# A change to a kernel

A Trainium2 kernel in raw Bass. Each change is traced through the code before it is run; then its result is given, and at the end why.

## The inputs

The reference program's inputs, by name, type and shape:

~~~text
L0_attn_x: float32 [8, 1024, 256]
L0_attn_Wa: float32 [256, 16]
L0_attn_ba: float32 [16]
L0_attn_We: float32 [256, 16]
L0_attn_be: float32 [16]
L0_attn_Wi: float32 [256, 256]
L0_attn_Wo: float32 [256, 256]
L0_attn_Wv: float32 [256, 256]
L0_attn_Wout: float32 [256, 256]
L0_attn_chi: float32 [16]
L0_attn_beta_p: float32 [16]
L0_attn_iv_p: float32 [16]
L0_attn_ov_p: float32 [16]
L0_ffn_wqkv: float32 [2, 256, 1536]
L0_ffn_q_scale: float32 [2, 64]
L0_ffn_k_scale: float32 [2, 64]
L0_ffn_wo: float32 [2, 512, 256]
L0_ffn_ln_g: float32 [2, 256]
L0_ffn_ln_b: float32 [2, 256]
L0_ffn_w1: float32 [2, 256, 1364]
L0_ffn_b1: float32 [2, 1364]
L0_ffn_w2: float32 [2, 682, 256]
L0_ffn_b2: float32 [2, 256]
L0_c: float32 [8, 256]
L0_wmod: float32 [256, 1536]
~~~

## The kernel

This version passes the check below. Parts that the changes do not touch are left out, as marked.

~~~python
from contextlib import ExitStack
import numpy as np
import concourse.bass as bass
from concourse import mybir
F32 = mybir.dt.float32
BF16 = mybir.dt.bfloat16
ALU = mybir.AluOpType
ACT = mybir.ActivationFunctionType
AX = mybir.AxisListType
P = 128
B, T, D = 8, 1024, 256
NT = T // P
DC = D // P
HALF = 512
NH = T // HALF
H, DH = 16, 16
G = 4
NG = H // G
PART = 3
PAIRS_Q = (0, 0, 0, 1, 1, 2)
PAIRS_K = (0, 1, 2, 0, 1, 0)
KS = DH * len(PAIRS_Q)
NU = NG * NH
# ... lines 24 to 35 stand in the diff
INNER = LH * LD
HID = 682
FC = -(-HID // P)
FR = HID - (FC - 1) * P
# ... lines 40 to 42 left out
SET_SILU, SET_ANGLE, SET_MOD, SET_ALL, ID_ALL = 3, 7, 23, 37, 7
def build(nc, x, Wa, ba, We, be, Wi, Wo, Wv, Wout, Wout_sw, head_vec, sgn, wqkv, q_scale, k_scale,
# ... lines 45 to 48 left out
    parts_d = nc.dram_tensor("parts_d", (2, PART, D, T), BF16, kind="Internal").ap()
    ctx = ExitStack()
    with ctx:
        def sem(name):
            return ctx.enter_context(nc.semaphore(name))
        def res(name, shape, dt=F32):
            return ctx.enter_context(nc.sbuf_tensor(name, shape, dt))
# ... lines 56 to 63 left out
        wqkv_sb = res("wqkv_sb", [P, LAYERS, DC, 3 * INNER])
        wo_sb = res("wo_sb", [P, LAYERS, INNER // P, D])
        w1_sb = res("w1_sb", [P, LAYERS, DC, 2 * HID])
        w2_sb = res("w2_sb", [P, LAYERS, FC, D])
        b1_sb = res("b1_sb", [P, LAYERS, 2, FC])
# ... lines 69 to 105 stand in the diff
            mr = tmp("mr", [P, TU])
            m3 = tmp("m3", [P, PART, TU], BF16)
            mrow = tmp("mrow", [PART * TU, 2, P], BF16)
# ... lines 109 to 114 stand in the diff
            S = [dict(
                u0=tmp(f"u0_s{s}", [P, D]),
                u=tmp(f"u_s{s}", [P, D]),
                mask=tmp(f"mask_s{s}", [P, 2 * P]),
                x1n=tmp(f"x1n_s{s}", [P, 6]),
                uT=tmp(f"uT_s{s}", [P, LAYERS, 2 * P + 4]),
# ... lines 121 to 140 left out
                o=tmp(f"o_s{s}", [P, D]),
            ) | {"bk": 4 * s} for s in range(2)]
        psum = ctx.enter_context(nc.psum_tensor("psum", [P, 8, HALF], F32))
# ... lines 144 to 149 stand in the diff
        s_set_pe = sem("s_set_pe")
        s_set_out = sem("s_set_out")
        s_x_in = sem("s_x_in")
# ... lines 153 to 158 stand in the diff
        s_hT = sem("s_hT")
        s_proj = sem("s_proj")
        s_part = sem("s_part")
# ... lines 162 to 167 left out
        s_stack_in = [sem(f"s_stack_in{k}") for k in range(2)]
# ... lines 169 to 174 left out
        s_vg = sem("s_vg")
# ... lines 176 to 181 left out
        s_conv = sem("s_conv")
# ... lines 183 to 186 left out
        s_xr_in = sem("s_xr_in")
# ... lines 188 to 192 left out
        for s in range(2):
            S[s].update({"s_" + n: sem(f"s{s}_{n}") for n in (
                "mask_in ln0_ag ln0_rs ln0 uT_ps carry uT qkv sq vev ssum "
                "rn rope kn qkT_ps qz kT s_ps sm exp rz pn pT_ps pT o_ps oT kvprev "
                "wo_ps u1 sh_ps sh ub ln_ag ln_rs hl hl_ps hlT g_ps gelu act w2_ps u2 "
                "oo out").split()})
        X, Y = S
# ... lines 200 to 229 stand in the diff
                load(wmod_sb[:], wmod.rearrange("(k p) n -> p k n", p=P))
                load(hv[:], head_vec)
                load(sgnc[:], sgn)
                load(wout_sb[:, 0], Wout.rearrange("(k p) n -> p k n", p=P))
                load(wout_sb[:, 1], Wout_sw.rearrange("(k p) n -> p k n", p=P))
                load(rope_sb[:], rope)
                for l in range(LAYERS):
                    for n, v in ((0, q_scale), (1, k_scale)):
                        load(scl[:, l, n, :], v[l].partition_broadcast(P))
                        load(scl[:, l, 2 + n, 0:LD // 2], v[l, LD // 2:LD].partition_broadcast(P))
                        load(scl[:, l, 2 + n, LD // 2:LD], v[l, 0:LD // 2].partition_broadcast(P))
                load(wi_sb[:, 0], Wi.rearrange("(k p) n -> p k n", p=P))
                load(wi_sb[:, 1], Wo.rearrange("(k p) n -> p k n", p=P))
                load(wvea[:, :, 0:D], Wv.rearrange("(k p) n -> p k n", p=P))
                load(wvea[:, :, D:D + H], We.rearrange("(k p) n -> p k n", p=P))
# ... lines 245 to 263 stand in the diff
            sp.wait_ge(s_set_dve, SET_ALL)
            sp.nop(nofuse=True)
            for l in range(LAYERS):
                sp.dma_start(tab_d.rearrange("t p (l n) -> l p t n", l=LAYERS)[l],
                             tabs[:, :, l].rearrange("p t a d -> p t (a d)")).then_inc(s_set_out, 16)
# ... lines 269 to 284 stand in the diff
                    sp.nop(nofuse=True)
                    qk, m, h = n // 4, (n // 2) % 2, n % 2
                    sp.dma_start(parts_d[qk, :, m * P:(m + 1) * P, h * HALF:(h + 1) * HALF]
# ... lines 288 to 291 left out
            def stacks(b, g, prev=True):
                if g > 1:
                    sp.wait_ge(s_st_ps, b * (NU * 16) + 32 * (g - 1))
                    sp.nop(nofuse=True)
                elif prev:
                    sp.wait_ge(s_st_ps, b * (NU * 16) + 32 * (g - 1))
# ... lines 298 to 309 stand in the diff
                for s in range(PART):
                    sp.dma_start(
                        stack[KS + s:KS + s + 1, (u // 2) % 2, 0, u % 2].rearrange("o h (a q) -> o (h a) q", q=P),
                        mrow[s * TU:(s + 1) * TU, u % 2, :]
                    ).then_inc(s_m_in[u % 2], 16)
            def x_in(b, prev=True):
# ... lines 316 to 322 stand in the diff
                sp.dma_start(x1_d.rearrange("b (t p) d -> p b t d", p=P)[:, bass.ds(b, 1)], xr[:].unsqueeze(1)).then_inc(s_x1_out, 16)
            def batch(b, more):
                for u in range(1, NU):
# ... lines 326 to 332 stand in the diff
                    stacks(b + 1, 0)
                    stacks(b + 1, 1)
                    maxima_in(b + 1, 0)
# ... lines 336 to 347 stand in the diff
            sp.wait_ge(s_x1_out, B * 16)
            sp.nop(nofuse=True)
            with sp.Fori(0, B // 2) as i:
# ... lines 351 to 353 left out
                for s in range(2):
                    sp.dma_start(modF[:, s].rearrange("p a d -> p (a d)"),
                                 md[bass.ds(i * (12 * D) + (6 * s + 3) * D, 3 * D)].partition_broadcast(P)).then_inc(s_xs0_in, 16)
                for lo, hi, done in ((0, 1, s_xs0_in), (1, NT, s_xs_in)):
                    for s in range(2):
                        sp.dma_start(xs[:, s, lo:hi].unsqueeze(1),
                                     x1_d.rearrange("b (t p) d -> p b t d", p=P)[:, bass.ds(i * 2 + s, 1), lo:hi]).then_inc(done, 16)
                sp.wait_ge(s_zero, i * 8 + 10)
                sp.nop(nofuse=True)
                def tables(t, it, wait):
# ... lines 364 to 367 left out
                    sp.dma_start(tab[:].rearrange("p l a d -> p (l a d)"),
                                 tab_d[bass.ds(t, 1)].rearrange("o p n -> p (o n)")).then_inc(s_tab_in, 16)
# ... lines 370 to 390 left out
                last = i * NT + (NT - 1)
                store(X, 0, NT - 1, last)
                store(Y, 1, NT - 1, last)
            for w in S:
                sp.wait_ge(w["s_out"], FREE + 16 * (B // 2) * NT)
                sp.nop(nofuse=True)
        @block.tensor
        def _(pe):
            pe.wait_ge(s_wts, 16 * loads[0])
            pe.wait_ge(s_id, ID_ALL)
            pe.wait_ge(s_set_dve, SET_SILU)
            for n in range(3):
                for k in range(DC):
                    mm = pe.matmul(psum[0:B, n, :], cT[:, k, :], wmod_sb[:, k, n * HALF:(n + 1) * HALF],
                                   start=(k == 0), stop=(k == DC - 1))
            mm.then_inc(s_set_pe, 1)
            pe.wait_ge(s_set_dve, SET_ALL)
            pe.wait_ge(s_ones, 3)
# ... lines 409 to 415 stand in the diff
                    pe.wait_ge(s_max, b * (NU * MU) + (c - 1))
                for t in range(4):
                    mm = pe.transpose(psum[:, 6 + c % 2, t * P:(t + 1) * P], hn[:, 4 * hf + t, k * P:(k + 1) * P], ident[:])
                mm.then_inc(s_hT_ps, 1)
            def project(b, n, k):
                qk, m, h = n // 4, (n // 2) % 2, n % 2
# ... lines 422 to 425 left out
                mm = pe.matmul(psum[:, 6 + n % 2, :], wi_sb[:, qk, k, m * P:(m + 1) * P],
                               hT[:, k, h * HALF:(h + 1) * HALF], start=(k == 0), stop=(k == DC - 1))
                if k == DC - 1:
                    mm.then_inc(s_proj, 1)
            def v_tile(b, t, prev):
# ... lines 431 to 435 left out
                for k in range(DC):
                    mm = pe.matmul(psum[:, t % 4, 0:D + NEA], hT[:, k, t * P:(t + 1) * P], wvea[:, k, :],
# ... lines 438 to 460 left out
            def st(b, e, pair):
# ... lines 462 to 466 left out
                for h in (2 * pair, 2 * pair + 1):
                    mm = pe.matmul(psum[:, h, :], stack[0:KS + PART, (u // 2) % 2, 1, kc // 4, h, (kc % 4) * P:(kc % 4 + 1) * P],
                                   stack[0:KS + PART, (u // 2) % 2, 0, u % 2, h, :], start=True, stop=True)
                mm.then_inc(s_st_ps, 1)
            def pv(b, e, pair):
                u, kc = e // NT, e % NT
                if pair == 0:
                    pe.wait_ge(s_exp, b * (NU * 16) + (2 * e + 2))
                    if kc == 0:
                        pe.wait_ge(s_vg, b * (NG * 2) + (u // 2 * 2 + 2))
                for h in (2 * pair, 2 * pair + 1):
                    mm = pe.matmul(psum[h * VW:(h + 1) * VW, 4 + u % 2, :], vg[:, (u // 2) % 2, kc, h, :],
                                   pr[:, e % 2, h, :], start=(kc == 0), stop=(kc == NT - 1))
                if pair == 1:
                    mm.then_inc(s_pv, 1)
            def result(b, u):
                pe.wait_ge(s_osb, b * NU + u + 1)
                for t in range(NT // NH):
                    mm = pe.transpose(psum[:, 4 + u % 2, t * P:(t + 1) * P], o_sb[:, t * P:(t + 1) * P], ident[:])
# ... lines 486 to 493 stand in the diff
            def out_tile(b, t):
                if t == 0:
                    for e in range(2):
                        pe.wait_ge(s_cvT[e], b * 2 + 2)
                    pe.wait_ge(s_wga, b + 1)
                if t >= 2:
                    pe.wait_ge(s_x1, FREE + b * NT + t - 1)
                for k in range(DC):
                    mm = pe.matmul(psum[:, 2 + t % 2, 0:D], cvT[:, k, t * P:(t + 1) * P], wga[:, k, :],
                                   start=(k == 0), stop=(k == DC - 1))
                mm.then_inc(s_att_ps, 1)
            def start(b, last=None):
                interleave(lambda q: score_job(b, q), lambda t: last is not None and out_tile(last, t),
                           lambda: maxima(b, 0))
                if last is not None:
                    pe.wait_ge(s_x1, FREE + last * NT + NT)
                st(b, 0, 0)
                st(b, 0, 1)
            def batch(b, more):
                for e in range(NU * NT):
# ... lines 514 to 516 left out
                    for k in range(4):
# ... lines 518 to 526 left out
                        if k < 2 and more and 2 <= ahead < 2 + BLOCKS:
                            project(b + 1, ahead - 2, k)
                        if k == 1 and kc == 2 and u > 0:
                            result(b, u - 1)
# ... lines 531 to 546 stand in the diff
                else:
                    for t in range(NT):
# ... lines 549 to 561 left out
            def w2_block(w, l, n):
                bk = w["bk"]
                hid = w["pT"][:].rearrange("p h k n -> p (h k) n")
                pe.wait_ge(w["s_act"], n * FC + FC)
                for cc in range(FC):
                    rows = P if cc < FC - 1 else FR
                    mm = pe.matmul(psum[:, bk, 0:D], hid[0:rows, cc, :], w2_sb[0:rows, l, cc, :],
                                   start=(cc == 0), stop=(cc == FC - 1))
                mm.then_inc(w["s_w2_ps"], 1)
            def blk(name, w, l, it, prev=True):
                n, bk = it * 2 + l, w["bk"]
# ... lines 573 to 575 left out
                elif name == "uT":
                    src = w["u0"] if l == 0 else w["u"]
                    if l == 0:
                        pe.wait_ge(w["s_ln0"], it * 3 + 3)
                    if l == 1 or prev:
                        pe.wait_ge(w["s_u2"], n)
# ... lines 582 to 596 stand in the diff
                    pe.wait_ge(w["s_kn"], n + 1)
                    for m in range(2 * INNER // P):
                        mm = pe.transpose(psum[:, bk + m // 4, (m % 4) * P:(m % 4 + 1) * P],
                                          qk[:, m * P:(m + 1) * P], ident[:])
                        if m % 4 == 3:
                            mm.then_inc(w["s_qkT_ps"], 1)
                elif name in ("s0", "s1", "s2", "s3"):
# ... lines 604 to 608 left out
                    for h in (2 * int(name[1]), 2 * int(name[1]) + 1):
                        mm = pe.matmul(psum[:, bk + h // 2, (h % 2) * 2 * P:(h % 2 + 1) * 2 * P], w["qz"][:, h, :],
                                       w["kT"][:, l, h // 2, :], start=True, stop=True)
                    mm.then_inc(w["s_s_ps"], 1)
                elif name == "p":
                    for h in range(LH):
                        if h % 2 == 0:
                            pe.wait_ge(w["s_pn"], n * 4 + (h // 2 + 1))
                        for kb in range(2):
                            mm = pe.transpose(psum[:, bk + h // 2, (2 * (h % 2) + kb) * P:(2 * (h % 2) + kb + 1) * P],
# ... lines 619 to 621 left out
                    for m in range(LH // 2):
                        pe.wait_ge(w["s_pT"], n * 4 + (m + 1))
                        for kb in range(2):
                            for h in (2 * m, 2 * m + 1):
                                mm = pe.matmul(psum[(h % 2) * LD:(h % 2 + 1) * LD, bk, m * P:(m + 1) * P],
# ... lines 627 to 629 left out
                elif name in ("woa", "wob"):
# ... lines 631 to 633 left out
                    for k in range(half_k) if name == "woa" else range(half_k, 2 * half_k):
                        mm = pe.matmul(psum[:, bk + 1, 0:D], w["oT"][:, k, :], wo_sb[:, l, k, :],
# ... lines 636 to 642 left out
                elif name == "h":
                    pe.wait_ge(w["s_hl"], n * 2 + 2)
                    for k in range(DC):
                        mm = pe.transpose(psum[:, bk, k * P:(k + 1) * P], w["hl"][:, k * P:(k + 1) * P], ident[:])
                    mm.then_inc(w["s_hl_ps"], 1)
                elif name in ("w1a", "w1b"):
                    if name == "w1a":
                        pe.wait_ge(w["s_hlT"], n * 2 + 2)
                    for m in range(2 * FC - 2) if name == "w1a" else range(2 * FC - 2, 2 * FC):
                        cc, rows = m % FC, P if m % FC < FC - 1 else FR
                        col = (HID if m < FC else 0) + cc * P
                        for k in range(DC):
                            mm = pe.matmul(psum[0:rows, bk + 1 + m // 4, (m % 4) * P:(m % 4 + 1) * P],
                                           w1_sb[:, l, k, col:col + rows], w["hlT"][:, k, :],
                                           start=(k == 0), stop=(k == DC - 1))
                        if m % 4 == 3:
                            mm.then_inc(w["s_g_ps"], 1)
                else:
# ... lines 661 to 666 stand in the diff
                with pe.Fori(1, NT) as t:
                    for l in range(LAYERS):
                        half(l, i * NT + t, blk)
                last = i * NT + (NT - 1)
                w2_block(X, 1, last * 2 + 1)
# ... lines 672 to 675 left out
        def _(act):
            act.wait_ge(s_wts, 16 * loads[0])
            act.activation(ce[:], cT[:], ACT.Exp, scale=-1.0).then_inc(s_set_act, 1)
            act.activation(he[:, 0:3], hv[:, 0:3], ACT.Exp, scale=-1.0).then_inc(s_set_act, 1)
            act.activation(he[:, 3], hv[:, 3], ACT.Tanh).then_inc(s_set_act, 1)
            act.wait_ge(s_set_dve, SET_ANGLE)
            act.activation(hc[:, 4], hc[:, 2], ACT.Sin).then_inc(s_set_act, 1)
            act.activation(hc[:, 5], hc[:, 3], ACT.Sin).then_inc(s_set_act, 1)
# ... lines 684 to 719 left out
            def blk(name, w, l, it):
# ... lines 721 to 758 left out
                elif name == "D":
                    gl = w["pT"][:].rearrange("p h k n -> p (h k) n")
                    for cc in range(FC):
                        rows = P if cc < FC - 1 else FR
                        if cc % 4 == 0:
                            act.wait_ge(w["s_g_ps"], n * 3 + (cc // 4 + 1))
                        act.activation(gl[0:rows, cc, :], psum[0:rows, bk + 1 + cc // 4, (cc % 4) * P:(cc % 4 + 1) * P],
                                       ACT.Gelu, bias=b1_sb[0:rows, l, 1, cc:cc + 1]).then_inc(w["s_gelu"], 1)
            def turn(l, it, prev=True):
# ... lines 768 to 776 left out
                if prev:
                    blk("D", Y, *before)
                blk("C", X, l, it)
                blk("A", Y, l, it)
                blk("H", X, l, it)
# ... lines 782 to 787 stand in the diff
                turn(1, i * NT)
                with act.Fori(1, NT) as t:
                    for l in range(LAYERS):
                        turn(l, i * NT + t)
                last = i * NT + (NT - 1)
                for name in "ECD":
                    blk(name, Y, 1, last)
        @block.vector
        def _(dve):
            chain = [0]
            def link(ins):
# ... lines 799 to 804 stand in the diff
            link(dve.reciprocal(ce[:], ce[:]))
            link(dve.tensor_tensor(cT[:], cT[:], ce[:], ALU.mult))
            assert chain[0] == SET_SILU
            dve.wait_ge(s_set_act, 3)
            link(dve.tensor_scalar(he[:, 0:3], he[:, 0:3], 1.0, None, ALU.add))
# ... lines 810 to 831 left out
            for k in range(DC):
                link(dve.tensor_scalar(wout_sb[:, 0, k], wout_sb[:, 0, k], hc[:, 5, k:k + 1], None, ALU.mult))
                link(dve.scalar_tensor_tensor(out=wfold[:, k], in0=wout_sb[:, 1, k], scalar=hc[:, 4, k:k + 1],
                                              in1=wout_sb[:, 0, k], op0=ALU.mult, op1=ALU.add))
            for l in range(LAYERS):
                for a in range(4):
# ... lines 838 to 852 stand in the diff
                dve.tensor_copy(hT[:, k, hf * HALF:(hf + 1) * HALF], psum[:, 6 + c % 2, :]).then_inc(s_hT, 1)
            def split_block(b, n):
                c0, ps = b * (4 * BLOCKS), psum[:, 6 + n % 2, :]
# ... lines 856 to 858 left out
                dve.wait_ge(s_part, c0 + (4 * n + 1))
                dve.tensor_tensor(rest[:, n % 2], ps, parts[:, n % 4, 0], ALU.subtract).then_inc(s_part, 1)
                dve.wait_ge(s_part, c0 + (4 * n + 2))
                dve.tensor_copy(parts[:, n % 4, 1], rest[:, n % 2]).then_inc(s_part, 1)
                dve.wait_ge(s_part, c0 + (4 * n + 3))
                dve.tensor_tensor(parts[:, n % 4, 2], rest[:, n % 2], parts[:, n % 4, 1], ALU.subtract).then_inc(s_part, 1)
            def logits(b, prev):
                if prev:
                    dve.wait_ge(s_conv, b * NU)
                    dve.wait_ge(s_vg, b * (2 * NG))
                for t in range(NT):
                    dve.wait_ge(s_v_ps, b * NT + t + 1)
                    dve.wait_ge(s_v, b * NT + t + 1)
                    dve.tensor_tensor(zt[:, t, :], psum[:, t % 4, D:D + NEA], bias_ea[:], ALU.add).then_inc(s_z, 1)
# ... lines 873 to 882 left out
            def split(b, u):
                c0 = b * (NU * 5)
                dve.wait_ge(s_max, b * (NU * MU) + (u * MU + MU))
                if u > 0:
                    dve.wait_ge(s_mT_ps, b * NU + u)
                dve.tensor_tensor(m2[:], mx[:, u % 2, :, 0], mx[:, u % 2, :, 1], ALU.max).then_inc(s_msplit, 1)
                dve.wait_ge(s_msplit, c0 + (u * 5 + 1))
                dve.tensor_copy(m3[:, 0], m2[:]).then_inc(s_msplit, 1)
                dve.wait_ge(s_msplit, c0 + (u * 5 + 2))
                dve.tensor_tensor(mr[:], m2[:], m3[:, 0], ALU.subtract).then_inc(s_msplit, 1)
                dve.wait_ge(s_msplit, c0 + (u * 5 + 3))
                dve.tensor_copy(m3[:, 1], mr[:]).then_inc(s_msplit, 1)
                dve.wait_ge(s_msplit, c0 + (u * 5 + 4))
                dve.tensor_tensor(m3[:, 2], mr[:], m3[:, 1], ALU.subtract).then_inc(s_msplit, 1)
            def rows(b, u):
                dve.wait_ge(s_mT_ps, b * NU + u + 1)
                dve.wait_ge(s_m_in[u % 2], FREE + b * (48 * NG) + 48 * (u // 2))
                dve.tensor_copy(mrow[:, u % 2, :], bank_bf16(4 + u % 2)[0:PART * TU, 0:P]).then_inc(s_mrow, 1)
            def normalise(b, u):
# ... lines 902 to 904 left out
                c0 = b * (NU * 3)
                if u > 0:
                    dve.wait_ge(s_conv, b * NU + u)
                dve.tensor_tensor(den[:], ov[:, :, :, DH + 1], zt[:, t0:t0 + nt, H + G * g:H + G * (g + 1)], ALU.mult).then_inc(s_den, 1)
                dve.wait_ge(s_den, c0 + (u * 3 + 1))
                dve.tensor_tensor(den[:], ov[:, :, :, DH], den[:], ALU.add).then_inc(s_den, 1)
                dve.wait_ge(s_den, c0 + (u * 3 + 2))
                dve.reciprocal(den[:], den[:]).then_inc(s_den, 1)
                dve.wait_ge(s_den, c0 + (u * 3 + 3))
                dve.tensor_tensor(cv[:, t0:t0 + nt, G * DH * g:G * DH * (g + 1)].rearrange("p t (h i) -> p t h i", i=DH),
                                  ov[:, :, :, 0:DH], den[:].unsqueeze(3).broadcast_to([P, nt, G, DH]), ALU.mult) \
                    .then_inc(s_conv, 1)
            def residual(b, t):
                if t == 0:
                    dve.wait_ge(s_xr_in, b * 16 + 16)
                dve.wait_ge(s_att_ps, b * NT + t + 1)
                dve.tensor_tensor(xr[:, t, :], psum[:, 2 + t % 2, 0:D], xr[:, t, :], ALU.add).then_inc(s_x1, 1)
            def start(b, last=None):
                def take(q):
# ... lines 924 to 930 stand in the diff
                    for k in range(4):
                        q = AHEAD + 4 * e + k
# ... lines 933 to 954 left out
                for c in (1, 3):
                    dve.wait_ge(s_cvT_ps, b * 4 + c + 1)
                    dve.tensor_copy(cvT[:, c % 2, (c // 2) * HALF:(c // 2 + 1) * HALF], psum[:, CV_BANKS[c], :]) \
                        .then_inc(s_cvT[1], 1)
                if more:
                    gates(b + 1)
                    start(b + 1, last=b)
# ... lines 962 to 970 stand in the diff
                split_block(0, n)
            logits(0, False)
            gates(0)
            start(0)
            with dve.Fori(0, B - 1) as b:
                batch(b, True)
            batch(B - 1, False)
            def ln0(w, s, t, it):
                x1 = xs[:, s, bass.ds(t, 1), :].rearrange("p o d -> p (o d)")
                dve.bn_stats(w["x1n"][:], x1).then_inc(w["s_ln0_ag"], 1)
                dve.wait_ge(w["s_ln0_ag"], it * 2 + 1)
                dve.nop(nofuse=True)
                dve.bn_aggr(w["mv0"][:], w["x1n"][:]).then_inc(w["s_ln0_ag"], 1)
            def ln0_end(w, s, t, it):
                x1 = xs[:, s, bass.ds(t, 1), :].rearrange("p o d -> p (o d)")
                dve.wait_ge(w["s_ln0_rs"], it * 2 + 2)
                dve.tensor_scalar(w["u0"][:], x1, w["mv0"][:, 0:1], w["rs0"][:], ALU.subtract, ALU.mult).then_inc(w["s_ln0"], 1)
                dve.wait_ge(w["s_ln0"], it * 3 + 1)
                dve.tensor_tensor(w["u0"][:], w["u0"][:], modF[:, s, 1], ALU.mult).then_inc(w["s_ln0"], 1)
                dve.wait_ge(w["s_ln0"], it * 3 + 2)
                dve.tensor_tensor(w["u0"][:], w["u0"][:], modF[:, s, 0], ALU.add).then_inc(w["s_ln0"], 1)
# ... lines 992 to 1002 left out
            def blk(name, w, l, it, prev=True):
# ... lines 1004 to 1094 left out
                elif name == "D2":
# ... lines 1096 to 1100 left out
                    for cc in range(FC):
                        rows, m = (P if cc < FC - 1 else FR), FC + cc
                        dve.scalar_tensor_tensor(out=gl[0:rows, cc, :],
                                                 in0=psum[0:rows, bk + 1 + m // 4, (m % 4) * P:(m % 4 + 1) * P],
                                                 scalar=b1_sb[0:rows, l, 0, cc:cc + 1], in1=gl[0:rows, cc, :],
                                                 op0=ALU.add, op1=ALU.mult).then_inc(w["s_act"], 1)
            def turn(l, t, it, prev=True, ahead=True):
# ... lines 1108 to 1117 left out
                if prev:
                    blk("C1", Y, *before)
                blk("B1", X, l, it)
                if prev:
                    blk("C2", Y, *before)
                blk("B2", X, l, it)
# ... lines 1124 to 1132 stand in the diff
                    blk("D2", Y, *before)
                if l == 1 and ahead:
                    for s in range(2):
                        ln0(S[s], s, t + 1, it + 1)
                blk("F", Y, l, it, prev)
                blk("U", Y, l, it)
# ... lines 1139 to 1147 stand in the diff
                blk("B2a", Y, l, it)
# ... lines 1149 to 1154 stand in the diff
                for s in range(2):
                    ln0(S[s], s, 0, i * NT)
                for s in range(2):
# ... lines 1158 to 1164 left out
                last = i * NT + (NT - 1)
# ... lines 1166 to 1176 left out
        def _(gp):
# ... lines 1178 to 1188 left out
            for n, base in enumerate((1, 1 - P)):
                gp.wait_ge(s_id, 4 + n)
                gp.nop(nofuse=True)
                gp.affine_select(out=turned[:], in_=turned[:], compare_op=ALU.not_equal, fill=1.0, base=base,
# ... lines 1193 to 1209 stand in the diff
                gp.wait_ge(s_stats1, b * (2 * NT) + 2 * NT)
                gp.nop(nofuse=True)
                gp.tensor_scalar(rs1[:], mv1[:, :, 1], LN_EPS, 1.0, ALU.add, ALU.mult).then_inc(s_ln1, 1)
                gp.wait_ge(s_ln1, c0 + 1)
                gp.nop(nofuse=True)
                gp.tensor_tensor(rs1[:], rs1[:], neghalf[:, 0:NT], ALU.pow).then_inc(s_ln1, 1)
                gp.wait_ge(s_ln1, c0 + 2)
                gp.nop(nofuse=True)
# ... lines 1218 to 1230 stand in the diff
                    gp.wait_ge(s_v, b * NT + NT)
                    gp.nop(nofuse=True)
                if g > 1:
# ... lines 1234 to 1236 left out
                gp.tensor_tensor(vg[:, g % 2, :, :, 0:DH], vt[:, :, G * DH * g:G * DH * (g + 1)].rearrange("p t (h i) -> p t h i", i=DH),
                                 e.unsqueeze(3).broadcast_to([P, NT, G, DH]), ALU.mult).then_inc(s_vg, 1)
                gp.tensor_copy(vg[:, g % 2, :, :, DH], e).then_inc(s_vg, 1)
            def batch(b, more):
# ... lines 1241 to 1243 left out
                gp.nop(nofuse=True)
                gp.tensor_tensor(wga[:], wfold[:], modA[:, 2].unsqueeze(1).broadcast_to([P, DC, D]), ALU.mult).then_inc(s_wga, 1)
                values(b, 2)
# ... lines 1247 to 1253 stand in the diff
            def ln0(w, it):
                gp.wait_ge(w["s_ln0_ag"], it * 2 + 2)
                gp.nop(nofuse=True)
                gp.tensor_scalar(w["rs0"][:], w["mv0"][:, 1:2], LN_EPS, 1.0, ALU.add, ALU.mult).then_inc(w["s_ln0_rs"], 1)
# ... lines 1258 to 1260 left out
            def blk(name, w, l, it):
                n = it * 2 + l
                if name == "A":
                    gp.wait_ge(w["s_ssum"], n + 1)
                    gp.nop(nofuse=True)
                    gp.tensor_scalar(w["ss"][:], w["ss"][:], 1e-24, None, ALU.max).then_inc(w["s_rn"], 1)
                    for half_h in (slice(LH, 2 * LH), slice(0, LH)):
                        gp.wait_ge(w["s_rn"], n * 4 + 1)
                        gp.nop(nofuse=True)
                        gp.tensor_tensor(w["rn"][:, half_h], w["ss"][:, half_h], neghalf[:, 0:LH], ALU.pow).then_inc(w["s_rn"], 1)
                    gp.wait_ge(w["s_rn"], n * 4 + 3)
                    gp.nop(nofuse=True)
                    gp.tensor_scalar(w["rn"][:, 0:LH], w["rn"][:, 0:LH], 8.0, 1.0, ALU.mult, ALU.mult).then_inc(w["s_rn"], 1)
                elif name == "C":
                    gp.wait_ge(w["s_o_ps"], n + 1)
                    gp.nop(nofuse=True)
                    gp.tensor_copy(w["v"][:, l, 0, :], w["v"][:, l, 1, :]).then_inc(w["s_kvprev"], 1)
                    gp.tensor_copy(w["kT"][:, l, :, 0:P], w["kT"][:, l, :, P:2 * P]).then_inc(w["s_kvprev"], 1)
                elif name == "D":
                    gp.wait_ge(w["s_ln_ag"], n * 3 + 3)
                    gp.nop(nofuse=True)
                    gp.tensor_scalar(w["rs"][:], w["mv"][:, 1:2], LN_EPS, 1.0, ALU.add, ALU.mult).then_inc(w["s_ln_rs"], 1)
                    gp.wait_ge(w["s_ln_rs"], n * 2 + 1)
                    gp.nop(nofuse=True)
                    gp.tensor_tensor(w["rs"][:], w["rs"][:], neghalf[:, 0:1], ALU.pow).then_inc(w["s_ln_rs"], 1)
# ... lines 1286 to 1370 left out
~~~

## The check

Each version is built for the chip and then run in the instruction-level simulator with its race detector on. The run must end, and the outputs must be finite and agree with the reference within bounds. A version can fail by a data race, a semaphore race, a deadlock, NaN or inf, wrong values, a read of memory that it has not written, or a refusal by the build. The simulator fills memory that was never written with NaN and refuses most reads of bytes that still belong to an earlier tile.

## Change 1, to the kernel above

~~~diff
--- before.py
+++ after.py
@@ -24,12 +24,12 @@
 TU = G * NT // NH
 MU = TU * NH
 BLOCKS = 8
-LN1_ALL = 4 + NT
+LN1_ALL = 2 + NT
 AHEAD = MU + 12
 NEXT = -(-(NU * MU - AHEAD) // 4)
-CV_BANKS = (4, 0, 5, 1)
-STATS = 5 * NT + 1
-STACK_IN = 16 * 2 * len(PAIRS_Q) * NH
+CV_BANKS = (4, 5, 0, 1)
+STATS = 4 * NT + 6
+STACK_IN = 16 * 2 * len(PAIRS_Q)
 VW = 32
 NEA = 2 * H
 LAYERS, LH, LD = 2, 8, 64
@@ -69,37 +69,40 @@
         b2_sb = res("b2_sb", [P, LAYERS, D])
         lnv = res("lnv", [P, LAYERS, 2, DC])
         neghalf = res("neghalf", [P, 2 * LH])
-        with ExitStack() as scope:
-            def tmp(name, shape, dt=F32):
-                return scope.enter_context(nc.sbuf_tensor(name, shape, dt))
-            wmod_sb = tmp("wmod_sb", [P, DC, 6 * D])
-            cT = tmp("cT", [P, DC, B])
-            ce = tmp("ce", [P, DC, B])
-            modsb = tmp("modsb", [B, 6 * D])
-            sg = tmp("sg", [B, 2, D])
-            hv = tmp("hv", [P, 4, DC])
-            he = tmp("he", [P, 4, DC])
-            hc = tmp("hc", [P, 6, DC])
-            sgnc = tmp("sgnc", [P, DC])
-            wout_sb = tmp("wout_sb", [P, 2, DC, D])
-            rope_sb = tmp("rope_sb", [P, NT, 4, LD])
-            scl = tmp("scl", [P, LAYERS, 4, LD])
-            tabs = tmp("tabs", [P, NT, LAYERS, 4, LD])
-        with ExitStack() as scope:
+        def nested(stack):
+            return lambda name, shape, dt=F32: stack.enter_context(nc.sbuf_tensor(name, shape, dt))
+        with ExitStack() as scope_a:
+            tmp = nested(scope_a)
             modA = tmp("modA", [P, 3, D])
             hn = tmp("hn", [P, NT, D])
+            xr = tmp("xr", [P, NT, D])
+            st1 = tmp("st1", [P, NT, 6])
+            mv1 = tmp("mv1", [P, NT, 2])
+            rs1 = tmp("rs1", [P, NT])
+            with ExitStack() as scope:
+                tmp = nested(scope)
+                wmod_sb = tmp("wmod_sb", [P, DC, 6 * D])
+                cT = tmp("cT", [P, DC, B])
+                ce = tmp("ce", [P, DC, B])
+                modsb = tmp("modsb", [B, 6 * D])
+                sg = tmp("sg", [B, 2, D])
+                hv = tmp("hv", [P, 4, DC])
+                he = tmp("he", [P, 4, DC])
+                hc = tmp("hc", [P, 6, DC])
+                sgnc = tmp("sgnc", [P, DC])
+                wout_sb = tmp("wout_sb", [P, 2, DC, D])
+                rope_sb = tmp("rope_sb", [P, NT, 4, LD])
+                scl = tmp("scl", [P, LAYERS, 4, LD])
+                tabs = tmp("tabs", [P, NT, LAYERS, 4, LD])
+            tmp = nested(scope_a)
             hT = tmp("hT", [P, DC, T])
             cv = tmp("cv", [P, NT, D])
-            xr = tmp("xr", [P, NT, D])
             parts = tmp("parts", [P, 4, PART, HALF], BF16)
             rest = tmp("rest", [P, 2, HALF])
             o_sb = tmp("o_sb", [P, HALF])
             stack = tmp("stack", [P, 2, 2, NH, G, HALF], BF16)
             vg = tmp("vg", [P, 2, NT, G, VW])
             pr = tmp("pr", [P, 2, G, HALF])
-            st1 = tmp("st1", [P, NT, 6])
-            mv1 = tmp("mv1", [P, NT, 2])
-            rs1 = tmp("rs1", [P, NT])
             zt = tmp("zt", [P, NT, NEA])
             mx = tmp("mx", [P, 2, TU, NH])
             m2 = tmp("m2", [P, TU])
@@ -109,6 +112,7 @@
             den = tmp("den", [P, NT // NH, G])
         vt, cvT = hn, hT
         with ExitStack() as scope:
+            tmp = nested(scope)
             tab = tmp("tab", [P, LAYERS, 4, LD])
             xs = tmp("xs", [P, 2, NT, D])
             modF = tmp("modF", [P, 2, 3, D])
@@ -144,6 +148,7 @@
         def bank_bf16(k):
             return psum[:, k, :].bitcast(BF16)
         s_wts = sem("s_wts")
+        s_wf = sem("s_wf")
         s_id = sem("s_id")
         s_set_act = sem("s_set_act")
         s_set_dve = sem("s_set_dve")
@@ -153,6 +158,7 @@
         s_mod_in = sem("s_mod_in")
         s_stats1 = sem("s_stats1")
         s_ln1 = sem("s_ln1")
+        s_hn = sem("s_hn")
         s_wga = sem("s_wga")
         s_ones = sem("s_ones")
         s_hT_ps = sem("s_hT_ps")
@@ -200,30 +206,36 @@
         def half(l, it, do, prev=True):
             before = (1 - l, it - 1 if l == 0 else it)
             for step in ("Xw2 Ys2 XuT Ys3 Xq01 Yp Xq2a Ywoa Ywob Xt Ysh Xq2b Xs0 Xs1 Xs2 Yh Xs3 Yw1a Yw1b "
-                         "Xp | Yw2 Xwoa YuT Xwob Yq0 Xsh Yq1 Yq2a Xh Yq2b Xw1a Yt Xw1b Ys0 Ys1").split():
+                         "Xp | Yw2 Xwoa YuT Xwob Yq0a Xsh Yq0b Yq2a Xh Yq2b Xw1a Yt Xw1b Ys0 Ys1").split():
                 if step == "|":
                     prev, before = True, (l, it)
                 elif step[0] == "X":
                     do(step[1:], X, l, it)
                 elif prev:
                     do(step[1:], Y, *before)
-        def interleave(score, tile, rows):
+        def interleave(score, tile, rows, behind=0):
             tiles = iter(range(NT))
-            for _ in range(3):
+            for _ in range(5):
                 tile(next(tiles))
             for q in range(AHEAD):
                 if q == MU + 4:
                     rows()
                 score(q)
-                if q % 6 == 5 and q < 30:
+                if q - behind in (5, 11, 17):
                     tile(next(tiles))
         block = ctx.enter_context(nc.Block())
-        loads = [0]
+        loads = [0, 0]
         @block.sync
         def _(sp):
             def load(dst, src):
                 loads[0] += 1
                 sp.dma_start(dst, src).then_inc(s_wts, 16)
+            def load_f(dst, src):
+                loads[1] += 1
+                sp.dma_start(dst, src).then_inc(s_wf, 16)
+            def x_load(dst, b):
+                return sp.dma_start(dst[:].unsqueeze(1), x.rearrange("b (t p) d -> p b t d", p=P)[:, bass.ds(b, 1)])
+            x_load(hn, 0).then_inc(s_x_in, 16)
             with nc.allow_non_contiguous_dma("small set-up vectors"):
                 for k in range(DC):
                     load(cT[:, k, :], c.rearrange("b (k p) -> k p b", p=P)[k])
@@ -245,19 +257,6 @@
                 load(wvea[:, :, D + H:D + NEA], Wa.rearrange("(k p) n -> p k n", p=P))
                 load(bias_ea[:, 0:H], be.partition_broadcast(P))
                 load(bias_ea[:, H:NEA], ba.partition_broadcast(P))
-                for l in range(LAYERS):
-                    load(wqkv_sb[:, l], wqkv[l].rearrange("(k p) n -> p k n", p=P))
-                    load(wo_sb[:, l], wo[l].rearrange("(k p) n -> p k n", p=P))
-                    load(w1_sb[:, l], w1[l].rearrange("(k p) n -> p k n", p=P))
-                    load(w2_sb[:, l, 0:FC - 1], w2[l, 0:(FC - 1) * P].rearrange("(k p) n -> p k n", p=P))
-                    load(w2_sb[0:FR, l, FC - 1], w2[l, (FC - 1) * P:HID])
-                    for n in range(2):
-                        o = n * HID
-                        load(b1_sb[:, l, n, 0:FC - 1], b1[l, o:o + (FC - 1) * P].rearrange("(k p) -> p k", p=P))
-                        load(b1_sb[0:FR, l, n, FC - 1:FC], b1[l, o + (FC - 1) * P:o + HID].unsqueeze(1))
-                    load(b2_sb[:, l], b2[l].partition_broadcast(P))
-                    load(lnv[:, l, 0], ln_g[l].rearrange("(k p) -> p k", p=P))
-                    load(lnv[:, l, 1], ln_b[l].rearrange("(k p) -> p k", p=P))
             sp.wait_ge(s_set_dve, SET_MOD)
             sp.nop(nofuse=True)
             sp.dma_start(mod_d, modsb[:]).then_inc(s_set_out, 16)
@@ -269,16 +268,16 @@
             sp.wait_ge(s_set_out, 16 * (1 + LAYERS))
             sp.nop(nofuse=True)
             md = mod_d.rearrange("b n -> (b n)")
-            def next_x(b, prev=True):
-                if prev:
-                    sp.wait_ge(s_wga, b)
-                    sp.nop(nofuse=True)
+            def modulation(b):
                 sp.dma_start(modA[:].rearrange("p a d -> p (a d)"),
                              md[bass.ds(b * (6 * D), 3 * D)].partition_broadcast(P)).then_inc(s_mod_in, 16)
-                if prev:
-                    sp.wait_ge(s_vg, b * (2 * NG))
-                    sp.nop(nofuse=True)
-                sp.dma_start(hn[:].unsqueeze(1), x.rearrange("b (t p) d -> p b t d", p=P)[:, bass.ds(b, 1)]).then_inc(s_x_in, 16)
+            def next_x(b):
+                sp.wait_ge(s_wga, b)
+                sp.nop(nofuse=True)
+                modulation(b)
+                sp.wait_ge(s_vg, b * (2 * NG))
+                sp.nop(nofuse=True)
+                x_load(hn, b).then_inc(s_x_in, 16)
             def split_out(b):
                 for n in range(BLOCKS):
                     sp.wait_ge(s_part, b * (4 * BLOCKS) + (4 * n + 4))
@@ -298,12 +297,10 @@
                     sp.nop(nofuse=True)
                 for qk, order in ((0, PAIRS_Q), (1, PAIRS_K)):
                     for s, part in enumerate(order):
-                        for hf in range(NH):
-                            sp.dma_start(
-                                stack[s * DH:(s + 1) * DH, g % 2, qk, hf],
-                                parts_d[qk, part, g * G * DH:(g + 1) * G * DH, hf * HALF:(hf + 1) * HALF]
-                                .rearrange("(h i) t -> i h t", i=DH)
-                            ).then_inc(s_stack_in[g % 2], 16)
+                        sp.dma_start(
+                            stack[s * DH:(s + 1) * DH, g % 2, qk],
+                            parts_d[qk, part, g * G * DH:(g + 1) * G * DH, :].rearrange("(h i) (a t) -> i a h t", i=DH, a=NH)
+                        ).then_inc(s_stack_in[g % 2], 16)
             def maxima_in(b, u):
                 sp.wait_ge(s_mrow, b * NU + u + 1)
                 sp.nop(nofuse=True)
@@ -316,7 +313,7 @@
                 if prev:
                     sp.wait_ge(s_x1_out, b * 16)
                     sp.nop(nofuse=True)
-                sp.dma_start(xr[:].unsqueeze(1), x.rearrange("b (t p) d -> p b t d", p=P)[:, bass.ds(b, 1)]).then_inc(s_xr_in, 16)
+                x_load(xr, b).then_inc(s_xr_in, 16)
             def x1_out(b):
                 sp.wait_ge(s_x1, FREE + b * NT + NT)
                 sp.nop(nofuse=True)
@@ -326,7 +323,7 @@
                     maxima_in(b, u)
                     if u % 2 == 0 and u < NU - 2:
                         stacks(b, u // 2 + 1)
-                    if u == NU - 3 and more:
+                    if u == NU - 4 and more:
                         next_x(b + 1)
                 if more:
                     split_out(b + 1)
@@ -336,12 +333,26 @@
                 x1_out(b)
                 if more:
                     x_in(b + 1)
-            next_x(0, prev=False)
+            modulation(0)
             x_in(0, prev=False)
             split_out(0)
             for g in range(2):
                 stacks(0, g, prev=False)
             maxima_in(0, 0)
+            with nc.allow_non_contiguous_dma("small set-up vectors"):
+                for l in range(LAYERS):
+                    load_f(wqkv_sb[:, l], wqkv[l].rearrange("(k p) n -> p k n", p=P))
+                    load_f(wo_sb[:, l], wo[l].rearrange("(k p) n -> p k n", p=P))
+                    load_f(w1_sb[:, l], w1[l].rearrange("(k p) n -> p k n", p=P))
+                    load_f(w2_sb[:, l, 0:FC - 1], w2[l, 0:(FC - 1) * P].rearrange("(k p) n -> p k n", p=P))
+                    load_f(w2_sb[0:FR, l, FC - 1], w2[l, (FC - 1) * P:HID])
+                    for n in range(2):
+                        o = n * HID
+                        load_f(b1_sb[:, l, n, 0:FC - 1], b1[l, o:o + (FC - 1) * P].rearrange("(k p) -> p k", p=P))
+                        load_f(b1_sb[0:FR, l, n, FC - 1:FC], b1[l, o + (FC - 1) * P:o + HID].unsqueeze(1))
+                    load_f(b2_sb[:, l], b2[l].partition_broadcast(P))
+                    load_f(lnv[:, l, 0], ln_g[l].rearrange("(k p) -> p k", p=P))
+                    load_f(lnv[:, l, 1], ln_b[l].rearrange("(k p) -> p k", p=P))
             with sp.Fori(0, B - 1) as b:
                 batch(b, True)
             batch(B - 1, False)
@@ -409,7 +420,7 @@
             def hT_group(b, c, prev):
                 k, hf = c // 2, c % 2
                 if c == 0:
-                    pe.wait_ge(s_ln1, b * LN1_ALL + LN1_ALL)
+                    pe.wait_ge(s_hn, b * 2 + 2)
                 if c >= 2:
                     pe.wait_ge(s_hT, b * 4 + c - 1)
                 elif prev:
@@ -486,8 +497,8 @@
                 mm.then_inc(s_oT_ps, 1)
             def cv_group(b, c):
                 hf, k = c // 2, c % 2
-                if c % 2 == 0:
-                    pe.wait_ge(s_conv, b * NU + NU - 1 + hf)
+                if c == 0:
+                    pe.wait_ge(s_conv, b * NU + NU)
                 for t in range(4):
                     mm = pe.transpose(psum[:, CV_BANKS[c], t * P:(t + 1) * P], cv[:, 4 * hf + t, k * P:(k + 1) * P], ident[:])
                 mm.then_inc(s_cvT_ps, 1)
@@ -531,16 +542,19 @@
                         if k == 1 and kc == 5 and u + 1 < NU:
                             maxima(b, u + 1)
                 if more:
-                    for t in range(4):
+                    for t in range(2):
                         v_tile(b + 1, t, True)
                 result(b, NU - 1)
                 if more:
-                    for t in range(4, NT):
+                    for t in range(2, NT):
                         v_tile(b + 1, t, True)
+                for c in range(2):
+                    cv_group(b, c)
+                if more:
                     v_done(b + 1)
                 else:
                     pe.wait_ge(s_exp, b * (NU * 16) + NU * 16)
-                for c in range(4):
+                for c in range(2, 4):
                     cv_group(b, c)
                 if more:
                     start(b + 1, last=b)
@@ -582,15 +596,17 @@
                     for k in range(DC):
                         mm = pe.transpose(psum[:, bk, k * P:(k + 1) * P], src[:, k * P:(k + 1) * P], ident[:])
                     mm.then_inc(w["s_uT_ps"], 1)
-                elif name in ("q01", "q0", "q1", "q2a", "q2b"):
-                    if name in ("q01", "q0"):
+                elif name in ("q01", "q0a", "q0b", "q2a", "q2b"):
+                    if name in ("q01", "q0a"):
                         pe.wait_ge(w["s_uT"], n + 1)
-                    for m in {"q01": (0, 1), "q0": (0,), "q1": (1,)}.get(name, (2,)):
-                        for k in {"q2a": (0,), "q2b": range(1, DC)}.get(name, range(DC)):
-                            mm = pe.matmul(psum[:, bk + m, :], w["uT"][:, l, k * (P + 1):k * (P + 1) + P],
-                                           wqkv_sb[:, l, k, m * INNER:(m + 1) * INNER],
-                                           start=(k == 0), stop=(k == DC - 1))
-                    if name not in ("q0", "q2a"):
+                    steps = [(m, k) for m in range(3) for k in range(DC)]
+                    steps = {"q01": steps[:2 * DC], "q0a": steps[:1], "q0b": steps[1:2 * DC],
+                             "q2a": steps[2 * DC:-1], "q2b": steps[-1:]}[name]
+                    for m, k in steps:
+                        mm = pe.matmul(psum[:, bk + m, :], w["uT"][:, l, k * (P + 1):k * (P + 1) + P],
+                                       wqkv_sb[:, l, k, m * INNER:(m + 1) * INNER],
+                                       start=(k == 0), stop=(k == DC - 1))
+                    if name not in ("q0a", "q2a"):
                         mm.then_inc(w["s_qkv"], 1)
                 elif name == "t":
                     qk = w["big"][:].rearrange("p h n -> p (h n)")
@@ -661,6 +677,7 @@
                     raise ValueError(name)
             def first(name, w, l, it):
                 blk(name, w, l, it, prev=l == 1)
+            pe.wait_ge(s_wf, 16 * loads[1])
             with pe.Fori(0, B // 2) as i:
                 half(0, i * NT, first, prev=False)
                 half(1, i * NT, first)
@@ -782,6 +799,7 @@
                 blk("V", Y, l, it)
                 blk("D", X, l, it)
                 blk("B", Y, l, it)
+            act.wait_ge(s_wf, 16 * loads[1])
             with act.Fori(0, B // 2) as i:
                 act.wait_ge(s_zero, i * 8 + 10)
                 turn(0, i * NT, prev=False)
@@ -799,6 +817,18 @@
                 chain[0] += 1
                 ins.then_inc(s_set_dve, 1)
                 dve.wait_ge(s_set_dve, chain[0])
+            def statistics(b, t):
+                if t == 0:
+                    dve.wait_ge(s_x_in, b * 16 + 16)
+                dve.bn_stats(st1[:, t, :], hn[:, t, :]).then_inc(s_stats1, 1)
+            def moments(b):
+                dve.wait_ge(s_stats1, b * (2 * NT) + NT)
+                dve.nop(nofuse=True)
+                for t in range(NT):
+                    dve.bn_aggr(mv1[:, t, :], st1[:, t, :]).then_inc(s_stats1, 1)
+            for t in range(NT):
+                statistics(0, t)
+            moments(0)
             dve.wait_ge(s_wts, 16 * loads[0])
             dve.wait_ge(s_set_act, 1)
             link(dve.tensor_scalar(ce[:], ce[:], 1.0, None, ALU.add))
@@ -838,15 +868,6 @@
                     link(dve.tensor_tensor(tabs[:, :, l, a], rope_sb[:, :, a],
                                            scl[:, l, a].unsqueeze(1).broadcast_to([P, NT, LD]), ALU.mult))
             assert chain[0] == SET_ALL, chain[0]
-            def statistics(b, t):
-                if t == 0:
-                    dve.wait_ge(s_x_in, b * 16 + 16)
-                dve.bn_stats(st1[:, t, :], hn[:, t, :]).then_inc(s_stats1, 1)
-            def moments(b):
-                dve.wait_ge(s_stats1, b * (2 * NT) + NT)
-                dve.nop(nofuse=True)
-                for t in range(NT):
-                    dve.bn_aggr(mv1[:, t, :], st1[:, t, :]).then_inc(s_stats1, 1)
             def take_hT(b, c):
                 k, hf = c // 2, c % 2
                 dve.wait_ge(s_hT_ps, b * 4 + c + 1)
@@ -924,7 +945,7 @@
                     maximum(b, q)
                     if q == MU - 1:
                         split(b, 0)
-                interleave(take, lambda t: last is not None and residual(last, t), lambda: rows(b, 0))
+                interleave(take, lambda t: last is not None and residual(last, t), lambda: rows(b, 0), behind=2)
             def batch(b, more):
                 for e in range(NU * NT):
                     u, kc = e // NT, e % NT
@@ -962,9 +983,11 @@
                 else:
                     for t in range(NT):
                         residual(b, t)
-            for t in range(NT):
-                statistics(0, t)
-            moments(0)
+            dve.wait_ge(s_mod_in, 16)
+            dve.wait_ge(s_ln1, LN1_ALL)
+            dve.tensor_tensor(hn[:], hn[:], modA[:, 1].unsqueeze(1).broadcast_to([P, NT, D]), ALU.mult).then_inc(s_hn, 1)
+            dve.wait_ge(s_hn, 1)
+            dve.tensor_tensor(hn[:], hn[:], modA[:, 0].unsqueeze(1).broadcast_to([P, NT, D]), ALU.add).then_inc(s_hn, 1)
             for c in range(4):
                 take_hT(0, c)
             for n in range(BLOCKS):
@@ -1124,9 +1147,9 @@
                 if prev:
                     blk("C3", Y, *before)
                 blk("B2a", X, l, it)
-                blk("B2b", X, l, it)
                 if prev:
                     blk("D1", Y, *before)
+                blk("B2b", X, l, it)
                 blk("B2c", X, l, it)
                 blk("B3", X, l, it)
                 if prev:
@@ -1139,9 +1162,9 @@
                 blk("C1", X, l, it)
                 blk("C2", X, l, it)
                 blk("C3", X, l, it)
+                blk("A2", Y, l, it)
                 if prev and l == 0:
                     finish(Y, 1, t - 1, it - 1)
-                blk("A2", Y, l, it)
                 blk("B1", Y, l, it)
                 blk("D2", X, l, it)
                 blk("B2", Y, l, it)
@@ -1149,6 +1172,8 @@
                 if l == 1 and ahead:
                     for s in range(2):
                         ln0_end(S[s], s, t + 1, it + 1)
+            dve.wait_ge(s_wf, 16 * loads[1])
+            dve.nop(nofuse=True)
             with dve.Fori(0, B // 2) as i:
                 dve.wait_ge(s_zero, i * 8 + 10)
                 dve.wait_ge(s_xs0_in, i * 64 + 64)
@@ -1193,17 +1218,6 @@
                                  pattern=[[-1, P]], channel_multiplier=1).then_inc(s_id, 1)
             gp.memset(neghalf[:], -0.5).then_inc(s_id, 1)
             gp.wait_ge(s_id, ID_ALL)
-            gp.wait_ge(s_set_dve, SET_ALL)
-            gp.wait_ge(s_set_out, 16 * (1 + LAYERS))
-            gp.nop(nofuse=True)
-            gp.memset(stack[KS:KS + PART, :, 1], -1.0).then_inc(s_ones, 1)
-            gp.wait_ge(s_ones, 1)
-            gp.nop(nofuse=True)
-            gp.memset(vg[:, :, :, :, DH:VW], 0.0).then_inc(s_ones, 1)
-            gp.wait_ge(s_ones, 2)
-            gp.nop(nofuse=True)
-            gp.memset(vg[:, :, :, :, DH + 1:DH + 2], 1.0).then_inc(s_ones, 1)
-            gp.wait_ge(s_ones, 3)
             gp.nop(nofuse=True)
             def norm(b):
                 c0 = b * LN1_ALL
@@ -1218,13 +1232,28 @@
                 for t in range(NT):
                     gp.tensor_scalar(hn[:, t, :], hn[:, t, :], mv1[:, t, 0:1], rs1[:, t:t + 1], ALU.subtract, ALU.mult) \
                         .then_inc(s_ln1, 1)
+            norm(0)
+            gp.wait_ge(s_set_dve, SET_ALL)
+            gp.wait_ge(s_set_out, 16 * (1 + LAYERS))
+            gp.wait_ge(s_ln1, LN1_ALL)
+            gp.nop(nofuse=True)
+            gp.memset(stack[KS:KS + PART, :, 1], -1.0).then_inc(s_ones, 1)
+            gp.wait_ge(s_ones, 1)
+            gp.nop(nofuse=True)
+            gp.memset(vg[:, :, :, :, DH:VW], 0.0).then_inc(s_ones, 1)
+            gp.wait_ge(s_ones, 2)
+            gp.nop(nofuse=True)
+            gp.memset(vg[:, :, :, :, DH + 1:DH + 2], 1.0).then_inc(s_ones, 1)
+            gp.wait_ge(s_ones, 3)
+            gp.nop(nofuse=True)
+            def modulate(b):
                 gp.wait_ge(s_mod_in, b * 16 + 16)
-                gp.wait_ge(s_ln1, c0 + (2 + NT))
+                gp.wait_ge(s_ln1, b * LN1_ALL + LN1_ALL)
                 gp.nop(nofuse=True)
-                gp.tensor_tensor(hn[:], hn[:], modA[:, 1].unsqueeze(1).broadcast_to([P, NT, D]), ALU.mult).then_inc(s_ln1, 1)
-                gp.wait_ge(s_ln1, c0 + (3 + NT))
+                gp.tensor_tensor(hn[:], hn[:], modA[:, 1].unsqueeze(1).broadcast_to([P, NT, D]), ALU.mult).then_inc(s_hn, 1)
+                gp.wait_ge(s_hn, b * 2 + 1)
                 gp.nop(nofuse=True)
-                gp.tensor_tensor(hn[:], hn[:], modA[:, 0].unsqueeze(1).broadcast_to([P, NT, D]), ALU.add).then_inc(s_ln1, 1)
+                gp.tensor_tensor(hn[:], hn[:], modA[:, 0].unsqueeze(1).broadcast_to([P, NT, D]), ALU.add).then_inc(s_hn, 1)
             def values(b, g):
                 if g == 0:
                     gp.wait_ge(s_gate, b * 3 + 3)
@@ -1247,7 +1276,7 @@
                 values(b, 3)
                 if more:
                     norm(b + 1)
-            norm(0)
+                    modulate(b + 1)
             with gp.Fori(0, B - 1) as b:
                 batch(b, True)
             batch(B - 1, False)
~~~

### Trace

**Step 1, the hunks in order.**
- Constants: LN1_ALL 12→10, CV_BANKS (4,0,5,1)→(4,5,0,1), STATS 41→38, STACK_IN 384→192.
- Allocation: modA, hn, xr, st1, mv1, rs1 now sit below the set-up tiles, and hT onward reuses the set-up bytes.
- New semaphores s_wf and s_hn.
- q0/q1 become q0a/q0b; `interleave` takes five tiles first and gains `behind`.
- Sync queue: x goes to hn first, layer weights move to `load_f`, next_x is split, each stack load is one DMA over both halves, next_x runs at u = NU-4.
- PE: s_hn wait, one s_conv wait, tail reorder, q steps, s_wf wait. ACT: s_wf wait.
- DVE: statistics(0) before set-up, modulation of batch 0, D1/B2b and A2/finish swaps, s_wf wait.
- GpSimd: norm(0) before the memsets; `modulate` split off.

**Step 2, overlay of set-up tiles.** Can a phase tile overwrite a set-up tile still in use? Offsets from the nested base: wmod_sb 0–12288, cT and ce to 12416, modsb to 18560, sg to 20608, small vectors to about 20,700, wout_sb to about 24,900, rope_sb to about 33,100, scl to about 35,100, tabs to about 51,500. On top: hT 0–8192, cv to 16384, parts to 28672, rest to 32768, o_sb to 34816, stack to 67584, vg to 75776. The set-up peak lies below the phase total, so space does not grow.

modsb and tabs are read by DMAs counted in s_set_out. The sync queue waits `16 * (1 + LAYERS)` before `modulation(0)`. DVE waits `s_mod_in, 16` before modulating, so hT and everything derived from it follows both. ACT's write of o_sb follows pv, which follows hT. GpSimd's stack and vg memsets keep their s_set_dve and s_set_out waits. The PE reads of wmod_sb precede the DVE set-up chain that consumes their result. hn, st1, mv1, rs1 and modA alias no set-up tile, which permits the early statistics.

**Step 3, batch-0 normalisation.** `x_load(hn, 0)` raises s_x_in to 16, and statistics(0, 0) waits 16. Eight bn_stats raise s_stats1 to 8, moments waits 8, then 16. `norm(0)` waits 16. neghalf is written before ID_ALL, still waited just above. s_ln1 runs 1, 2, then eight row operations to 10 = LN1_ALL. DVE waits 10 and modA, multiplies (s_hn 1), waits, adds (s_hn 2). hT_group(0, 0) waits 2. In-place hn with a broadcast SBUF operand is legal on DVE, and both inputs start at partition 0, so the quadrant hazard is absent.

For b=1, `modulate` increments s_hn to 3 and waits `b * 2 + 1` = 3, then 4; hT_group waits 4. At b=7 the values are 15 and 16. Are DVE's first two increments ordered against GpSimd's? values(0, 0) waits s_v for eight tiles, which follow hT, which follows s_hn 2. Ordered. The gate s_ones now depends on s_ln1, which depends only on x and DVE statistics, so there is no cycle.

**Step 4, next_x earlier.** At u=4 the sync queue does maxima_in(b, 4), stacks(b, 3) (waits 64 of s_st_ps in batch 0), then next_x(b+1). The modA load waits s_wga b+1. Could DVE's batch-0 read of modA still be running? split_out(0) earlier on the same queue waits s_part, downstream of that read; closed. The hn load waits all eight s_vg increments, so no values read of vt remains. values(b, 3) has its reuse wait in left-out lines. stacks(b, 3) needs only scores through e=31. DVE's x wait near e=38 lies behind that work; the exact placement through STATS is in left-out lines.

**Step 5, stack loads.** Six parts times two operands give 12 DMAs, 12·16 = 192 = STACK_IN. Destination `stack[..., g % 2, qk]` is [16,2,4,512]. The source rearranged to `i a h t` is [16,2,4,512] with the same halves and heads as the removed loop. Partitions come from dim 0 only. The source has four dimensions. Does any printed rule refuse that? The Trainium skill does not say, so it stays a builder risk.

**Step 6, batch tail on PE.** Now v_tile 0,1, result(b, 7), v_tile 2..7, cv 0,1, v_done, cv 2,3. Groups 0,1 use banks 4 and 5. Group 0 waits `s_conv ≥ b*8+8`, so normalise has finished reading bank 5 and earlier bank 4. Groups 2,3 use banks 0 and 1, shared with v tiles, and follow v_done (or the s_exp wait at the end).

cvT aliases hT: may a copy for c=1 overwrite hT before v tiles read it? All v tiles precede cv group 0, and the Trainium skill's TensorE page states that matmuls complete in program order, so s_cvT_ps covers them. On DVE, logits(b+1) waits s_conv for all of batch b, so normalise must lie before it; no cycle with v_tile's reuse. ACT's order of o_sb against v copies is left out: only two tiles now precede result, so an ACT that took tiles 2,3 first would block. No printed line shows that order.

**Step 7, interleave.** MU=32, AHEAD=44. PE takes tiles 0–4, then 5, 6, 7 after scores 5, 11, 17; DVE after maxima 7, 13, 19. Eight each. PE tile 7 waits residual 5, which DVE does after maximum 7; scores 6 and 7 precede tile 7 on PE. Tile 6 waits residual 4, already taken. rows at q=36 comes after all tiles. Tile 0 waits both s_cvT, so cv banks are drained before later writes there.

**Step 8, phase B PE.** steps = (0,0),(0,1),(1,0),(1,1),(2,0),(2,1). q0a takes one and q0b three, and q2a, q2b one each. s_qkv still rises by two per n. Xsh between q0a and q0b runs with w=X, whose base bank is 0, while Y's open group is in bank 4; Xsh's own lines are left out.

**Step 9, phase B DVE.** D1 Y now precedes B2b X. Could D1 wait on Yh, behind Xs0–Xs2, while those need B2b? The bodies are left out. Score pairs write separate banks bk..bk+3, so printed lines give no need for B2b between them. A2 before finish is also between left-out bodies. Neither shows a cycle.

**Step 10, weights.** All layer loads use s_wf, and loads[1] is final when later engines are written. PE, ACT and DVE wait the full count before their loops. The printed reads of w1_sb, w2_sb, wqkv_sb and b1_sb lie inside those loops. The buffers are in `res` and alias nothing. s_wts keeps its own exact count.

**Step 11, forecast.** No printed line yields a certain fault. The remaining risks are the four-dimensional stack source, ACT's tail order, and the D1/B2b swap. The riskiest new access is hT and parts over set-up tiles, closed by `dve.wait_ge(s_mod_in, 16)` behind the s_set_out wait. The forecast is a pass.

Verdict before the run: it passes the check (chance of passing: 66 in 100).

### Result

The version passed the check.

## Why change 1 passed

A near version failed with a data race:

~~~text
RaceCondition: Serialization hazard (Pool instruction with Q7 core 6 writing SBUF partitions 96-111 then Pool instruction with Q7 core 0 writing SBUF partitions 96-111): the earlier instruction is Pool instruction #22 and engine Pool is only synchronized with Pool instructions through #14 when the current instruction issues; two Q7 cores both reading, or both writing, the same 16 SBUF partitions at the same time can corrupt data and hang the Pool engine (seen on trn2 hardware). Make the Pool engine wait for the earlier instruction's completion before it issues the current one.
Earlier instruction:
[cut]
~~~

From that version to this one:

~~~diff
--- before.py
+++ after.py
@@ -1236,4 +1236,5 @@
             gp.wait_ge(s_set_dve, SET_ALL)
             gp.wait_ge(s_set_out, 16 * (1 + LAYERS))
+            gp.wait_ge(s_ln1, LN1_ALL)
             gp.nop(nofuse=True)
             gp.memset(stack[KS:KS + PART, :, 1], -1.0).then_inc(s_ones, 1)
~~~

The place that could most easily break is on GpSimd: `norm(0)` now runs before the set-up memsets. Its last eight operations write `hn[:, t, :]` on 128 partitions, so core 6 writes partitions 96-111. The next compute instruction is `gp.memset(stack[KS:KS + PART, :, 1], -1.0)`. KS is 16·6 = 96, and cores are counted from the operand's start partition, so core 0 writes there.

The bytes differ, but the message states the rule: two Q7 cores both writing the same 16 partitions at once can corrupt data and hang the Pool engine. The Trainium skill's GPSIMD page adds that consecutive Pool instructions are no barrier between cores.

The near version lacked only `gp.wait_ge(s_ln1, LN1_ALL)`. Its message gives #22 as the earlier instruction and Pool synchronized through #14. That is a gap of eight, likely the eight row operations after the `pow`, the last one awaited (`c0 + 2`). `s_set_dve` and `s_set_out` do not count Pool work.

With the line, `s_ln1` must reach 2 + 8 = 10, so every row operation is complete before the memset issues. In the earlier kernel the memsets came first, and `gp.wait_ge(s_ones, 3)` stood before `norm(0)`.

On a chip. No chip run of this version is shown, and a pass in the simulator leaves that open.

The trace in hindsight. The trace never met the risk that the near run shows. Step 3 read the deciding line only as "The gate s_ones now depends on s_ln1", asking about a cycle and not about Q7 cores, and step 11 named the overlay of hT and parts as riskiest. The forecast therefore held without closing the real hazard.

The pass settles for the build and the simulator the doubts over the four-dimensional stack source, ACT's order at the batch tail and the D1/B2b swap. Steps 4, 6, 8 and 9 leaned partly on left-out lines.

To carry over. When GpSimd work is moved so that an operand starting at a partition other than 0 follows a full-partition one, work out which Q7 core touches which 16 partitions in each, and look for a wait on the earlier instruction's completion even where the tensors differ.
